# A change to a kernel

A Trainium2 kernel in raw Bass. Each change is traced through the code before it is run; then its result is given, and at the end why.

## The inputs

From the reference program:

~~~python
kernel_name = 'mk_lm_tower_d1_tok_ids256_r4_ca94a4'
~~~

The reference program's inputs, by name, type and shape:

~~~text
x: int32 [2, 1024]
L0_tok_embedding: float32 [32000, 64]
L0_tok_gates: float32 [32000]
L0_attn_ln_g: float32 [64]
L0_attn_ln_b: float32 [64]
L0_attn_w1: float32 [64, 64]
L0_attn_b1: float32 [64]
L0_attn_w2: float32 [64, 64]
L0_attn_b2: float32 [64]
L0_attn_w3: float32 [64, 64]
L0_attn_b3: float32 [64]
L0_attn_down_w: float32 [64, 128]
L0_attn_down_b: float32 [64]
L0_attn_hconv_w: float32 [64, 64, 3]
L0_attn_hconv_b: float32 [64]
L0_attn_f_inproj: float32 [2, 256, 64]
L0_attn_f_convw: float32 [2, 128, 4]
L0_attn_f_convb: float32 [2, 128]
L0_attn_f_xproj: float32 [2, 36, 128]
L0_attn_f_dtw: float32 [2, 128, 4]
L0_attn_f_dtb: float32 [2, 128]
L0_attn_f_Alog: float32 [2, 128, 16]
L0_attn_f_D: float32 [2, 128]
L0_attn_f_outw: float32 [2, 64, 128]
L0_attn_f_rms: float32 [2, 64]
L0_attn_b_inproj: float32 [2, 256, 64]
L0_attn_b_convw: float32 [2, 128, 4]
L0_attn_b_convb: float32 [2, 128]
L0_attn_b_xproj: float32 [2, 36, 128]
L0_attn_b_dtw: float32 [2, 128, 4]
L0_attn_b_dtb: float32 [2, 128]
L0_attn_b_Alog: float32 [2, 128, 16]
L0_attn_b_D: float32 [2, 128]
L0_attn_b_outw: float32 [2, 64, 128]
L0_attn_b_rms: float32 [2, 64]
L0_ffn_gate_w: float32 [64, 64]
L0_ffn_lattice_weights: float32 [64, 64, 64]
L0_ffn_out_w: float32 [64, 64]
L0_ffn_out_b: float32 [64]
L0_ffn_ln_g: float32 [64]
L0_ffn_ln_b: float32 [64]
~~~

## The kernel

This version passes the check below. Parts that the changes do not touch are left out, as marked.

~~~python
from contextlib import ExitStack
import concourse.bass as bass
from concourse import mybir
F32 = mybir.dt.float32
F32R = mybir.dt.float32r
I32 = mybir.dt.int32
U32 = mybir.dt.uint32
ALU = mybir.AluOpType
ACT = mybir.ActivationFunctionType
AX_X = mybir.AxisListType.X
P = 128
V, D = 32000, 64
NB, T = 2, 1024
J = T // P
NC = NB * J
HALF = NC // 2 * D
DI, NS, TAPS, RANK = 128, 16, 4, 4
GR = P // NS
NG = DI // GR
H = 512
BLOCKS = 4
STEPS = 2 * NG
E, TOPK = 64, 6
ES, DS = 16, 8
NE, ND = E // ES, D // DS
NZ = NB * NE * ND
EPS = 1e-5
GATE_L = 1e9
BIG = 3.0e38
LOG_MOST = 80.0
WX, WZ, CW, XB, XC, X4, DTW = 0, 128, 256, 512, 640, 768, 896
RMS, CONVB, DTB, WPACK = 1024, 1025, 1026, 1027
RES = NG + 1
IDN, SUM, ONE, IOTA, CEPS, C1, CPACK = 0, 128, 256, 384, 448, 449, 450
SEL, SELE, SPACK = 0, 1024, 1536
W1, W2, W3, DOWN, GATEW, OUTW, HCONV = 0, 64, 128, 192, 256, 320, 384
LNG, LNB, B1, HB, MPACK = 576, 577, 578, 579, 580
R_B2, R_DOWNB, R_LNG, R_LNB, R_B3, R_OUTB, R_FG, R_FB = range(8)
DA_RING, U_RING, DTA_RING, HC_RING, H_RING = 2, 3, 8, 8, 8
# ... lines 40 to 48 stand in the diff
def step_no(unit, s):
    return 2 * STEPS * unit[0] + STEPS * unit[1] + s
def unit_no(unit):
    return 2 * unit[0] + unit[1]
def prep_no(unit, kind, k=0):
    i, b = unit
    if kind == K_MS:
        if isinstance(i, int) and unit == (0, 0):
            return k + 1
        i, b = (i, 0) if b else (i - 1, 1)
    first = 0 if b else 1
    at = {K_XI: 2 * k, K_Z: 2 * k + 1, K_DT: 4, K_DP: 4 + first + k, K_MS: 6 + first + k,
          K_BC: 8 + first + k}[kind]
    if isinstance(i, int) and (i, b) == (BLOCKS - 1, 1) and kind == K_BC:
        at -= 2
    return 2 + PER_BLOCK * i + 13 * b + at + 1
def x_at(i, b):
    return (NB * (i % 2) + b) * T
def x_no(slot, b, half):
    return 4 * slot + 2 * b + half + 1
def factor_steps(cur, nxt, s):
    def until(x):
# ... lines 71 to 77 stand in the diff
        prepare((0, 0), s)
        if s >= CUT:
            normalise((0, 1), s)
    for s in range(-AHEAD, CUT):
        slot((0, 0), None, (0, 1), s)
        if s >= 0:
            prepare((0, 1), s)
    def rest_of_block(i, last):
        for s in range(CUT, STEPS):
            slot((i, 0), None, (i, 1), s)
            prepare((i, 1), s)
            if not last:
                normalise((i + 1, 0), s)
        for s in range(STEPS):
            slot((i, 1), (i, 0), None if last else (i + 1, 0), s)
            if not last:
# ... lines 94 to 103 stand in the diff
def tower_kernel(nc, ids, table, wpack, outw, res, consts, spack, mpack, rows, lattice, out):
    with ExitStack() as ctx:
        def sb(name, shape, dt=F32):
            return ctx.enter_context(nc.sbuf_tensor(name, shape, dt))
        def sem(name):
            return ctx.enter_context(nc.semaphore(name))
        stack = [sb(f"stack{b}", [P, 4 * T], F32R) for b in range(NB)]
        hi, lo = sb("hi", [P, T], F32R), sb("lo", [P, T], F32R)
        sel = sb("sel", [P, SPACK], F32R)
        bank = [ctx.enter_context(nc.psum_tensor(f"bank{i}", [P, H], F32)) for i in range(8)]
        da_bank, u_bank, y_bank, p_bank = bank[0:2], bank[2:5], bank[5:7], bank[7]
        cst = sb("cst", [P, CPACK])
        mix = sb("mix", [P, MPACK])
# ... lines 117 to 128 left out
        hn = sb("hn", [P, NC * D])
        x2 = sb("x2", [P, NC * D])
# ... lines 131 to 135 left out
        small = sb("small", [P, 12 * NC])
        top8 = sb("top8", [P, NC * 8])
        arena = sb("arena", [P, ARENA])
        place = [0]
        def cut(n):
            place[0] += n
# ... lines 142 to 174 stand in the diff
        def stat(n):
            return small[:, n * NC:(n + 1) * NC]
        def spread(ap, n=D):
# ... lines 178 to 183 stand in the diff
            "ids_in", "cst_in", "mix_in", "row_in", "res_in", "lat_in"))
        w_in, outw_in, shifted = sem("w_in"), sem("outw_in"), sem("shifted")
        hi_moved, lo_moved = sem("hi_moved"), sem("lo_moved")
        sel_in, sel_done = sem("sel_in"), sem("sel_done")
        idx_step, gathered, hard_step = sem("idx_step"), sem("gathered"), sem("hard_step")
        tanh_done, h_done = sem("tanh_done"), sem("h_done")
        ln_step, ln_square, ln_rstd, ln_log = sem("ln_step"), sem("ln_square"), sem("ln_rstd"), sem("ln_log")
# ... lines 191 to 193 left out
        x_ready, x_squared, r_ready = sem("x_ready"), sem("x_squared"), sem("r_ready")
        xn_ready, w_scaled, xi_ready, z_ready = sem("xn_ready"), sem("w_scaled"), sem("xi_ready"), sem("z_ready")
        prep_mm, prep_read = sem("prep_mm"), sem("prep_read")
        dt_abs, dt_exp, dt_log, dt_made, u_made, hi_made, lo_made = (sem(n) for n in (
            "dt_abs", "dt_exp", "dt_log", "dt_made", "u_made", "hi_made", "lo_made"))
        da_mm, u_mm, dta_ready = sem("da_mm"), sem("u_mm"), sem("dta_ready")
# ... lines 200 to 241 stand in the diff
            sp.dma_start(idx_i[:, :], ids.rearrange("b (p j) -> p b j", j=J)).then_inc(ids_in, 16)
            sp.dma_start(cst[:, :], consts).then_inc(cst_in, 16)
            sp.dma_start(mix[:, :], mpack).then_inc(mix_in, 16)
            sp.dma_start(row[:, :], rows).then_inc(row_in, 16)
# ... lines 246 to 266 left out
            with sp.Fori(0, BLOCKS - 1) as i:
                moves((i, 1), (i + 1, 0))
                sp.wait_ge(prep_read, prep_no((i, 1), K_BC, 3))
                sp.dma_start(wraw[:, :], wpack[bass.ds(i * P + P, P), :]).then_inc(w_in, 16)
                moves((i + 1, 0), (i + 1, 1))
# ... lines 272 to 284 stand in the diff
            pool.wait_ge(idx_step, 5)
            for c in range(NC):
                nc.gpsimd.indirect_dma_start(
                    tok[:, c * (D + 1):(c + 1) * (D + 1)], None, table[:, :],
                    bass.IndirectOffsetOnAxis(ap=idx_u[:, c:c + 1], axis=0)).then_inc(gathered, 16)
            def slot(cur, prev, nxt, s):
# ... lines 291 to 300 left out
            def normalise(unit, s):
                i, b = unit
                w = unit_no(unit)
                if s == 23:
                    pool.wait_ge(r_ready, w + 1)
                    if not isinstance(i, int) or w > 0:
                        last = (i, 0) if b else (i - 1, 1)
# ... lines 308 to 310 left out
            def prepare(unit, s):
                b, w = unit[1], unit_no(unit)
                if s == 18:
                    pool.wait_ge(dt_log, w + 1)
                    nc.gpsimd.tensor_tensor(dl, dl, scr_c, ALU.add).then_inc(dt_made, 1)
# ... lines 316 to 327 stand in the diff
            def norm(n, src, sq):
                act.wait_ge(ln_step, 5 * n + 3)
                nc.scalar.activation(sq, src, ACT.Square).then_inc(ln_square, 1)
                act.wait_ge(ln_step, 5 * n + 4)
# ... lines 332 to 337 stand in the diff
            nc.scalar.copy(sel[:, :], sel_raw).then_inc(sel_done, 1)
            act.wait_ge(gathered, 16 * NC)
            nc.scalar.activation(stat(3), tiles(tok, D + 1)[:, :, D], ACT.Tanh).then_inc(tanh_done, 1)
# ... lines 341 to 427 left out
            def factor(unit, t):
# ... lines 429 to 439 left out
                    act.wait_ge(scan_done, n + 1 - DTA_RING)
                nc.scalar.activation(dta[t % DTA_RING], da_bank[t % DA_RING][:, :], ACT.Exp,
                                     scale=a_cur[:, g:g + 1]).then_inc(dta_ready, 1)
# ... lines 443 to 473 stand in the diff
                nc.vector.tensor_reduce(stat(4), tiles(src), AX_X, ALU.add).then_inc(ln_step, 1)
                dve.wait_ge(ln_step, 5 * n + 1)
                nc.vector.tensor_scalar(stat(5), stat(4), -1.0 / D, None, ALU.mult).then_inc(ln_step, 1)
                dve.wait_ge(ln_step, 5 * n + 2)
                nc.vector.tensor_tensor(tiles(cen), tiles(src), spread(stat(5)), ALU.add).then_inc(ln_step, 1)
                dve.wait_ge(ln_square, n + 1)
# ... lines 480 to 485 stand in the diff
            nc.vector.tensor_scalar(idx_g[:, :], idx_f[:, :], 0.0, float(V), ALU.is_lt, ALU.mult).then_inc(idx_step, 1)
            dve.wait_ge(idx_step, 2)
            nc.vector.tensor_tensor(idx_f[:, :], idx_f[:, :], idx_g[:, :], ALU.add).then_inc(idx_step, 1)
# ... lines 489 to 592 left out
            def slot(cur, prev, nxt, s):
# ... lines 594 to 614 left out
                if s == 22 and cur is not None:
                    add_out(cur, 0)
                if s == 4 and prev is not None:
# ... lines 618 to 713 stand in the diff
            def turn(src, q, made):
                for m in range(4):
                    c = 4 * q + m
                    last = nc.tensor.transpose(bank[q][0:D, m * P:(m + 1) * P], src[:, c * D:(c + 1) * D], ident)
                last.then_inc(made, 1)
# ... lines 719 to 804 left out
            def sum_states(unit, t0):
# ... lines 806 to 808 left out
                if k0 == 0:
                    if not (isinstance(unit[0], int) and unit_no(unit) == 0):
                        last = (unit[0], 0) if unit[1] else (unit[0] - 1, 1)
# ... lines 812 to 817 stand in the diff
                        after = nxt if kind != K_MS else (nxt[0] + 1, 0) if nxt[1] else (nxt[0], 1)
                        pe.wait_ge(prep_read, prep_no(after, kind, 1))
                for k in range(k0, k0 + 4):
                    q, m = divmod(group_of(k), 4)
                    last = nc.tensor.matmul(y_bank[half][32 * q:32 * q + 32, :],
# ... lines 823 to 831 left out
            def slot(cur, prev, nxt, s):
# ... lines 833 to 852 left out
                if s == 2 and prev is not None:
                    sum_states(prev, STEPS - 4)
                if s == 21 and cur is not None:
# ... lines 856 to 907 stand in the diff
                    pe.wait_ge(z_dve, dve_z.index(m) + 1)
# ... lines 909 to 926 stand in the diff
    for a in range(2):
        r = slice(a * D, (a + 1) * D)
        pack[r, WX:WX + DI] = inproj[:DI].T
# ... lines 930 to 996 left out
~~~

## The check

Each version is built for the chip and then run in the instruction-level simulator with its race detector on. The run must end, and the outputs must be finite and agree with the reference within bounds. A version can fail by a data race, a semaphore race, a deadlock, NaN or inf, wrong values, a read of memory that it has not written, or a refusal by the build. The simulator fills memory that was never written with NaN and refuses most reads of bytes that still belong to an earlier tile. The race detector takes semaphore waits and drains, with what follows from them, as order. Queue order serves between TensorE's matmuls and transposes, except in the row-tile case below; on another engine it does not order a compute instruction's write after an earlier compute instruction's read, whatever the distance. It also counts as data races, when nothing orders them, two engines on one PSUM bank and 32-partition quadrant, reads included; two matmuls from different row tiles of one tiling mode into one bank and quadrant; and two Pool instructions in which different Q7 cores both read or both write the same 16 partitions, the cores being counted from each operand's start partition. A wait on an engine's compute instruction covers its earlier compute instructions. Most reads of SBUF or PSUM bytes last written under another tensor's name are refused, padding included.

## Change 1, to the kernel above

~~~diff
--- before.py
+++ after.py
@@ -40,9 +40,11 @@
 AHEAD = 4
 LEAD = {5: 1, 6: 2, 7: 2, 8: 1, 15: 1, 16: 2, 17: 2, 18: 1}
 CUT = 9
+CLOSE = 7
 PER_BLOCK = 25
 ARENA = 34000
 ZRING = 6
+END = 12
 K_XI, K_Z, K_DT, K_DP, K_MS, K_BC = range(6)
 def group_of(k):
     return (k % 4) * 4 + k // 4
@@ -71,7 +73,7 @@
         return x + AHEAD + LEAD.get(x, 0)
     first = until(s - 1) + 1 if s > -AHEAD else 0
     return [(u, t % STEPS) for t in range(first, until(s) + 1) for u in ((cur if t < STEPS else nxt),) if u is not None]
-def run_slots(loop, slot, prepare, normalise):
+def run_slots(loop, slot, prepare, normalise, close):
     for s in range(CUT, STEPS):
         normalise((0, 0), s)
     for s in range(STEPS):
@@ -94,10 +96,14 @@
                 prepare((i + 1, 0), s)
                 if s >= CUT:
                     normalise((i + 1, 1), s)
+            elif s >= CLOSE:
+                close(0, s - CLOSE)
         for s in range(CUT):
             slot(None if last else (i + 1, 0), (i, 1), None if last else (i + 1, 1), s)
             if not last:
                 prepare((i + 1, 1), s)
+            else:
+                close(0, s + STEPS - CLOSE)
     with loop(0, BLOCKS - 1) as i:
         rest_of_block(i, False)
     rest_of_block(BLOCKS - 1, True)
@@ -142,33 +148,35 @@
             assert place[0] <= 45600
             return arena[:, place[0] - n:place[0]]
         xs = cut(2 * NB * T)
+        after_xs = place[0]
         xn2 = cut(T + 4)
         scr_a, scr_b, scr_c, scr_r = cut(T), cut(T), cut(T), cut(T)
-        after_xs = place[0]
-        xi = [cut(T) for _ in range(NB)]
-        sz = [cut(T) for _ in range(NB)]
         dl, uu = cut(T), cut(T)
-        brep = [cut(T) for _ in range(NB)]
-        crep = [cut(T) for _ in range(NB)]
+        xi, sz, brep, crep = [cut(T)], [cut(T)], [cut(T)], [cut(T)]
+        after_spare = place[0]
+        for tensor in (xi, sz, brep, crep):
+            tensor.append(cut(T))
+        before_steps = place[0]
         hcr = [cut(H) for _ in range(HC_RING)]
         yz = [cut(H) for _ in range(2)]
         dta = [cut(H) for _ in range(DTA_RING)]
         hst_all = cut(H_RING * H)
         hst = [hst_all[:, k * H:(k + 1) * H] for k in range(H_RING)]
-        place[0] = after_xs
+        place[0] = before_steps
         work_a, work_b, feat_t, x1p = cut(T), cut(T), cut(NB * T), cut(NB * (T + 2))
-        xcat = cut(NB * T)
         tok = cut(NC * (D + 1))
         sel_raw = cut(SPACK)
-        place[0] = 0
-        xrep, srep = cut(ND * NB * T), cut(NE * NB * T)
-        zring_all = cut(ZRING * T)
-        zring = [zring_all[:, k * T:(k + 1) * T] for k in range(ZRING)]
+        place[0] = after_xs
         lat = cut(NE * ND * D)
-        x3, lat_t = cut(T), xrep[:, 0:T]
-        x3_t = zring_all[0:D, 0:2 * T]
-        rest_of_gate, chosen, weighed = (srep[:, k * T:(k + 1) * T] for k in range(3))
-        ffn_a, ffn_b = hn[:, :], x2[:, :]
+        c_cat, c_feat = [cut(T) for _ in range(NB)], [cut(T) for _ in range(NB)]
+        c_a, c_b, c_rest, c_weighed, c_x = ([cut(J * D) for _ in range(NB)] for _ in range(5))
+        assert place[0] <= after_spare
+        c_mean = [hn[:, b * J * D:(b + 1) * J * D] for b in range(NB)]
+        c_gate = [x2[:, b * J * D:(b + 1) * J * D] for b in range(NB)]
+        srep = [xs[:, k * T:(k + 1) * T] for k in range(NE)]
+        place[0] = after_spare
+        xrep = [cut(T) for _ in range(ND)]
+        zring = [cut(T) for _ in range(ZRING)]
         x_stack, gate_stack = stack[0][:, 0:2 * T], stack[0][:, 2 * T:4 * T]
         def tiles(ap, w=D):
             return ap.rearrange("p (c d) -> p c d", d=w)
@@ -178,6 +186,10 @@
             return ap.unsqueeze(2).to_broadcast([P, NC, n])
         def row_of(n, tiles_=NC):
             return row[:, n * D:(n + 1) * D].unsqueeze(1).to_broadcast([P, tiles_, D])
+        def stat_of(b, n):
+            return small[:, n * NC + b * J:n * NC + (b + 1) * J]
+        def of_tile(ap):
+            return ap.unsqueeze(2).to_broadcast([P, J, D])
         def halves(ap):
             return [ap[:, 0:HALF], ap[:, HALF:2 * HALF]]
         ids_in, cst_in, mix_in, row_in, res_in, lat_in = (sem(n) for n in (
@@ -200,42 +212,37 @@
         last_saved = sem("last_saved")
         bx_done, scan_done, hc_done, hc_summed = sem("bx_done"), sem("scan_done"), sem("hc_done"), sem("hc_summed")
         yd_done, yz_done, out_mm = sem("yd_done"), sem("yz_done"), sem("out_mm")
-        cat_done, down_made, down_step = sem("cat_done"), sem("down_made"), sem("down_step")
+        cat_act, cat_dve, down_made, down_step = sem("cat_act"), sem("cat_dve"), sem("down_made"), sem("down_step")
         q_turned, q_kept, y3_made = sem("q_turned"), sem("q_kept"), sem("y3_made")
         x3_turned, x3_kept, gate_made, gate_step = sem("x3_turned"), sem("x3_kept"), sem("gate_made"), sem("gate_step")
-        gate_exp, rep_made = sem("gate_exp"), sem("rep_made")
+        gate_exp, rep_made, rep_kept = sem("gate_exp"), sem("rep_made"), sem("rep_kept")
         gate_turned, gate_high, gate_low = sem("gate_turned"), sem("gate_high"), sem("gate_low")
         x3_high, x3_low = sem("x3_high"), sem("x3_low")
-        rep_act, rep_dve = sem("rep_act"), sem("rep_dve")
         z_dve, z_pool, z_used = sem("z_dve"), sem("z_pool"), sem("z_used")
-        lat_act, lat_dve, proj_made, end_step = sem("lat_act"), sem("lat_dve"), sem("proj_made"), sem("end_step")
+        lat_kept, proj_made, end_step = sem("lat_kept"), sem("proj_made"), sem("end_step")
         top_done, out_ready, stored = sem("top_done"), sem("out_ready"), sem("stored")
-        x3_v, gate_v = tiles(x3), tiles(ffn_b)
-        pool_z = [n for n in range(NZ) if n % 3 == 2]
-        dve_z = [n for n in range(NZ) if n % 3 != 2]
-        REP_ORDER = [(part, q) for b in range(NB)
-                     for part in (0, *range(NE, NE + ND), *range(1, NE)) for q in (2 * b, 2 * b + 1)]
-        NREP = len(REP_ORDER)
-        REP_BANKS = 6
-        REP_DVE = [r for r in range(NREP) if r % 3 == 2]
-        REP_ACT = [r for r in range(NREP) if r % 3 != 2]
-        def spread_until(eng, r):
-            eng.wait_ge(rep_act, sum(k < r for k in REP_ACT))
-            eng.wait_ge(rep_dve, sum(k < r for k in REP_DVE))
-        def spread_ready(eng, m):
-            b, n = divmod(m, NE * ND)
+        NZB = NZ // NB
+        pool_z = [m for m in range(NZ) if (m % 2 == 1 if m < NZB else m % 3 == 2)]
+        dve_z = [m for m in range(NZ) if m not in pool_z]
+        SPREAD_AT = {0: [(0, 0), (0, NE), (0, NE + 1)], 7: [(0, 1)], 14: [(0, 2)], 21: [(0, 3)],
+                     NZB: [(1, NE + 6), (1, NE + 7), (1, 0), (1, 1)], NZB + 8: [(1, 2)], NZB + 16: [(1, 3)]}
+        for k in range(6):
+            SPREAD_AT[k + 1] = [(0, NE + k + 2)]
+            SPREAD_AT[26 + k] = [(1, NE + k)]
+        SPREADS = [part for m in sorted(SPREAD_AT) for part in SPREAD_AT[m]]
+        REP_BANKS = 5
+        def factors(m):
+            b, n = divmod(m, NZB)
             ei, di = divmod(n, ND)
-            spread_until(eng, 2 * (b * (NE + ND) + (di + 2 if ei == 0 else ND + ei + 1)))
-        def factors(m):
-            b, n = divmod(m, NE * ND)
-            ei, di = divmod(n, ND)
-            return (xrep[:, (NB * di + b) * T:(NB * di + b + 1) * T],
-                    srep[:, (NB * ei + b) * T:(NB * ei + b + 1) * T])
-        def rep_dst(r):
-            part, q = REP_ORDER[r]
-            base = srep[:, part * NB * T:(part + 1) * NB * T] if part < NE else \
-                xrep[:, (part - NE) * NB * T:(part - NE + 1) * NB * T]
-            return base[:, q * H:(q + 1) * H]
+            after = max(SPREADS.index((b, NE + di)), SPREADS.index((b, ei))) + 1
+            return xrep[di], srep[ei], 2 * after
+        def products_until(eng, m):
+            if sum(k < m for k in dve_z):
+                eng.wait_ge(z_dve, sum(k < m for k in dve_z))
+            if sum(k < m for k in pool_z):
+                eng.wait_ge(z_pool, sum(k < m for k in pool_z))
+        def second_bank(b, k):
+            return bank[5] if b or k > 16 else bank[6]
         block = ctx.enter_context(nc.Block())
         @block.sync
         def _(sp):
@@ -272,13 +279,14 @@
                 sp.wait_ge(out_mm, 4 * i + 4)
                 sp.dma_start(out_w[:, :], outw[bass.ds(i * P + P, P), :]).then_inc(outw_in, 16)
             moves((BLOCKS - 1, 1), None)
-            sp.wait_ge(cat_done, 4)
-            sp.wait_ge(down_made, 2)
+            sp.wait_ge(lo_moved, 64 * 2 * BLOCKS)
+            sp.wait_ge(hi_moved, 64 * 2 * BLOCKS)
+            sp.wait_ge(prep_read, prep_no((BLOCKS - 1, 1), K_BC, 3))
+            sp.wait_ge(yz_done, 4 * BLOCKS - 2)
             sp.dma_start(lat, lattice).then_inc(lat_in, 16)
-            sp.wait_ge(out_ready, 1)
             for b in range(NB):
-                sp.dma_start(out[b].rearrange("(p j) d -> p (j d)", j=J), ffn_a[:, b * J * D:(b + 1) * J * D]) \
-                    .then_inc(stored, 16)
+                sp.wait_ge(out_ready, b + 1)
+                sp.dma_start(out[b].rearrange("(p j) d -> p (j d)", j=J), c_mean[b]).then_inc(stored, 16)
             sp.wait_ge(stored, 32)
         @block.gpsimd
         def _(pool):
@@ -316,12 +324,13 @@
                 if s == 20:
                     pool.wait_ge(dt_made, w + 1)
                     nc.gpsimd.tensor_tensor(uu, dl, xi[b], ALU.mult).then_inc(u_made, 1)
-            run_slots(pool.Fori, slot, prepare, normalise)
-            for n in pool_z:
-                spread_ready(pool, n)
-                if n >= ZRING:
-                    pool.wait_ge(z_used, n + 1 - ZRING)
-                nc.gpsimd.tensor_tensor(zring[n % ZRING], *factors(n), ALU.mult).then_inc(z_pool, 1)
+            run_slots(pool.Fori, slot, prepare, normalise, lambda b, k: None)
+            for m in pool_z:
+                x, scores, after = factors(m)
+                pool.wait_ge(rep_kept, after)
+                if m >= ZRING:
+                    pool.wait_ge(z_used, m + 1 - ZRING)
+                nc.gpsimd.tensor_tensor(zring[m % ZRING], x, scores, ALU.mult).then_inc(z_pool, 1)
         @block.scalar
         def _(act):
             eps, one = cst[:, CEPS:CEPS + 1], cst[:, C1:C1 + 1]
@@ -332,6 +341,15 @@
                 nc.scalar.activation(stat(1), stat(0), ACT.Ln, bias=eps, scale=1.0 / D).then_inc(ln_log, 1)
                 act.wait_ge(ln_log, n + 1)
                 nc.scalar.activation(stat(2), stat(1), ACT.Exp, scale=-0.5).then_inc(ln_rstd, 1)
+            def deviation(n, b):
+                act.wait_ge(ln_step, 5 * n + 4)
+                nc.scalar.activation(stat_of(b, 1), stat_of(b, 0), ACT.Ln, bias=eps, scale=1.0 / D) \
+                    .then_inc(ln_log, 1)
+                act.wait_ge(ln_log, n + 1)
+                nc.scalar.activation(stat_of(b, 2), stat_of(b, 1), ACT.Exp, scale=-0.5).then_inc(ln_rstd, 1)
+            def square(n, src, sq):
+                act.wait_ge(ln_step, 5 * n + 3)
+                nc.scalar.activation(sq, src, ACT.Square).then_inc(ln_square, 1)
             act.wait_ge(a_capped, 1)
             nc.scalar.activation(alog[:, :], alog[:, :], ACT.Exp).then_inc(a_exp, 1)
             act.wait_ge(sel_in, 16)
@@ -443,31 +461,67 @@
             def slot(cur, prev, nxt, s):
                 for unit, t in factor_steps(cur, nxt, s):
                     factor(unit, t)
-            run_slots(act.Fori, slot, prepare, normalise)
-            act.wait_ge(x_ready, x_no(BLOCKS + 1, 1, 1))
-            for b in range(NB):
-                nc.scalar.copy(xcat[0:D, b * T:(b + 1) * T],
-                               xs[0:D, x_at(0, b):x_at(0, b) + T]).then_inc(cat_done, 1)
-            norm(2, work_a, work_b)
-            for q in range(4):
-                act.wait_ge(q_turned, q + 1)
-                nc.scalar.copy(feat_t[0:D, q * H:(q + 1) * H], bank[q][0:D, :]).then_inc(q_kept, 1)
-            norm(3, x3, ffn_a)
-            for q in range(4):
-                act.wait_ge(x3_turned, q + 1)
-                nc.scalar.copy(x3_t[:, q * H:(q + 1) * H], bank[q][0:D, :]).then_inc(x3_kept, 1)
-                nc.scalar.copy(x_stack[0:D, q * H:(q + 1) * H], bank[q][0:D, :]).then_inc(x3_high, 1)
-            act.wait_ge(gate_step, 3)
-            nc.scalar.activation(ffn_a, ffn_a, ACT.Exp).then_inc(gate_exp, 1)
-            for q in range(4):
-                act.wait_ge(gate_turned, q + 1)
-                nc.scalar.copy(gate_stack[0:D, q * H:(q + 1) * H], bank[q][0:D, :]).then_inc(gate_high, 1)
-            for r in REP_ACT:
-                act.wait_ge(rep_made, r + 1)
-                nc.scalar.copy(rep_dst(r), bank[r % REP_BANKS][:, :]).then_inc(rep_act, 1)
-            act.wait_ge(z_used, NZ)
-            nc.scalar.copy(lat_t[:, 0:H], bank[6][:, :]).then_inc(lat_act, 1)
-            norm(4, ffn_a, ffn_b)
+            def close(b, k):
+                n = 2 + 2 * b
+                if k == 0:
+                    act.wait_ge(x_ready, x_no(BLOCKS + 1, b, 1))
+                    act.wait_ge(prep_read, prep_no((BLOCKS - 1, 1), K_BC, 3))
+                    nc.scalar.copy(c_cat[b][0:D, :], xs[0:D, x_at(0, b):x_at(0, b) + T]).then_inc(cat_act, 1)
+                if k == 5:
+                    square(n, c_a[b], c_b[b])
+                if k == 7:
+                    deviation(n, b)
+                if k == 12:
+                    for half, src in enumerate((p_bank, second_bank(b, k))):
+                        act.wait_ge(q_turned, 2 * b + half + 1)
+                        nc.scalar.copy(c_feat[b][0:D, half * H:(half + 1) * H], src[0:D, :]).then_inc(q_kept, 1)
+                if k == 17:
+                    square(n + 1, c_x[b], c_mean[b])
+                if k == 19:
+                    deviation(n + 1, b)
+                if k == 22:
+                    for half, src in enumerate((p_bank, second_bank(b, k))):
+                        act.wait_ge(x3_turned, 2 * b + half + 1)
+                        nc.scalar.copy(c_feat[b][0:D, half * H:(half + 1) * H], src[0:D, :]).then_inc(x3_kept, 1)
+                        cols = slice((2 * b + half) * H, (2 * b + half + 1) * H)
+                        nc.scalar.copy(x_stack[0:D, cols], src[0:D, :]).then_inc(x3_high, 1)
+                if k == 27:
+                    act.wait_ge(gate_step, 9 * b + 2)
+                    nc.scalar.activation(c_mean[b], c_mean[b], ACT.Exp).then_inc(gate_exp, 1)
+                if k == 31:
+                    for half, src in enumerate((p_bank, second_bank(b, k))):
+                        act.wait_ge(gate_turned, 2 * b + half + 1)
+                        cols = slice((2 * b + half) * H, (2 * b + half + 1) * H)
+                        nc.scalar.copy(gate_stack[0:D, cols], src[0:D, :]).then_inc(gate_high, 1)
+            def end(b, k):
+                if k == 1:
+                    act.wait_ge(z_used, NZB * (b + 1))
+                    nc.scalar.copy(c_feat[b][:, 0:H], bank[6 + b][:, :]).then_inc(lat_kept, 1)
+                if k == 6:
+                    square(6 + b, c_a[b], c_b[b])
+                if k == 8:
+                    deviation(6 + b, b)
+            run_slots(act.Fori, slot, prepare, normalise, close)
+            close(1, 0)
+            for m in range(NZ + END):
+                for b, part in SPREAD_AT.get(m, ()):
+                    dst = srep[part] if part < NE else xrep[part - NE]
+                    if (b, part) == (0, 0):
+                        act.wait_ge(cat_act, 2)
+                        act.wait_ge(cat_dve, 2)
+                    if b:
+                        products_until(act, (part + 1) * ND if part < NE else NZB - ND + part - NE + 1)
+                    for half in range(2):
+                        r_ = 2 * SPREADS.index((b, part)) + half
+                        act.wait_ge(rep_made, r_ + 1)
+                        nc.scalar.copy(dst[:, half * H:(half + 1) * H], bank[r_ % REP_BANKS][:, :]) \
+                            .then_inc(rep_kept, 1)
+                if m < NZB:
+                    close(1, m + 1)
+                if NZB <= m < NZB + END:
+                    end(0, m - NZB)
+                if m >= NZ:
+                    end(1, m - NZ)
         @block.vector
         def _(dve):
             def norm(n, src, cen, sq, dst):
@@ -480,6 +534,18 @@
                 nc.vector.tensor_reduce(stat(0), tiles(sq), AX_X, ALU.add).then_inc(ln_step, 1)
                 dve.wait_ge(ln_rstd, n + 1)
                 nc.vector.tensor_tensor(tiles(dst), tiles(cen), spread(stat(2)), ALU.mult).then_inc(ln_step, 1)
+            def centre(n, b, src, cen):
+                nc.vector.tensor_reduce(stat_of(b, 4), tiles(src), AX_X, ALU.add).then_inc(ln_step, 1)
+                dve.wait_ge(ln_step, 5 * n + 1)
+                nc.vector.tensor_scalar(stat_of(b, 5), stat_of(b, 4), -1.0 / D, None, ALU.mult).then_inc(ln_step, 1)
+                dve.wait_ge(ln_step, 5 * n + 2)
+                nc.vector.tensor_tensor(tiles(cen), tiles(src), of_tile(stat_of(b, 5)), ALU.add).then_inc(ln_step, 1)
+            def sum_squares(n, b, sq):
+                dve.wait_ge(ln_square, n + 1)
+                nc.vector.tensor_reduce(stat_of(b, 0), tiles(sq), AX_X, ALU.add).then_inc(ln_step, 1)
+            def scale(n, b, cen, dst):
+                dve.wait_ge(ln_rstd, n + 1)
+                nc.vector.tensor_tensor(tiles(dst), tiles(cen), of_tile(stat_of(b, 2)), ALU.mult).then_inc(ln_step, 1)
             dve.wait_ge(ids_in, 16)
             nc.vector.tensor_copy(idx_f[:, :], idx_i[:, :]).then_inc(idx_step, 1)
             dve.wait_ge(idx_step, 1)
@@ -618,96 +684,145 @@
                     finish(prev, 1)
                 if s == 6 and prev is not None:
                     add_out(prev, 1)
-            run_slots(dve.Fori, slot, prepare, lambda unit, s: None)
-            dve.wait_ge(x_ready, x_no(BLOCKS + 1, 1, 1))
-            for b in range(NB):
-                nc.vector.tensor_copy(xcat[D:2 * D, b * T:(b + 1) * T],
-                                      xs[0:D, x_at(1, b):x_at(1, b) + T][:, ::-1]) \
-                    .then_inc(cat_done, 1)
-            for q in range(2):
-                dve.wait_ge(down_made, q + 1)
-                last = nc.vector.tensor_tensor(tiles(halves(work_b)[q]), tiles(bank[q][:, :]), row_of(R_DOWNB, J),
-                                               ALU.add).then_inc(down_step, 1)
-            dve.wait_ge(down_step, 2)
-            norm(2, work_b, work_a, work_b, work_b)
-            dve.wait_ge(ln_step, 15)
-            nc.vector.tensor_tensor(tiles(work_a), tiles(work_b), row_of(R_LNG), ALU.mult).then_inc(down_step, 1)
-            dve.wait_ge(down_step, 3)
-            nc.vector.tensor_tensor(tiles(work_b), tiles(work_a), row_of(R_LNB), ALU.add).then_inc(down_step, 1)
-            dve.wait_ge(down_step, 4)
-            nc.vector.tensor_tensor(work_a, work_b, x2[:, :], ALU.mult).then_inc(down_step, 1)
-            nc.vector.tensor_tensor(tiles(hn[:, :]), tiles(hn[:, :]), row_of(R_B3), ALU.add).then_inc(down_step, 1)
-            dve.wait_ge(down_step, 6)
-            nc.vector.tensor_tensor(h[:, :], h[:, :], hn[:, :], ALU.add).then_inc(down_step, 1)
-            dve.wait_ge(down_step, 7)
-            for q in range(2):
-                dve.wait_ge(y3_made, q + 1)
-                nc.vector.tensor_tensor(halves(h)[q], halves(h)[q], bank[4 + q][:, :], ALU.add).then_inc(down_step, 1)
-            dve.wait_ge(down_step, 9)
-            norm(3, h[:, :], x3, ffn_a, x3)
-            for q in range(4):
-                dve.wait_ge(x3_high, q + 1)
-                nc.vector.tensor_tensor(x_stack[D:2 * D, q * H:(q + 1) * H], bank[q][0:D, :],
-                                        x_stack[0:D, q * H:(q + 1) * H].bitcast(F32), ALU.subtract).then_inc(x3_low, 1)
-            for q in range(2):
-                dve.wait_ge(gate_made, q + 1)
-                nc.vector.tensor_copy(halves(ffn_b)[q], bank[4 + q][:, :]).then_inc(gate_step, 1)
-            dve.wait_ge(gate_step, 2)
-            for c in range(NC):
-                last = nc.vector.max(top8[:, 8 * c:8 * c + 8], ffn_b[:, c * D:(c + 1) * D])
-            last.then_inc(top_done, 1)
-            dve.wait_ge(top_done, 1)
-            top_v = top8[:, :].rearrange("p (c k) -> p c k", k=8)
-            nc.vector.tensor_tensor(tiles(ffn_a), gate_v, top_v[:, :, 0:1].to_broadcast([P, NC, D]), ALU.subtract) \
-                .then_inc(gate_step, 1)
-            dve.wait_ge(gate_step, 3)
-            nc.vector.memset(top_v[:, :, TOPK:8], BIG).then_inc(gate_step, 1)
-            dve.wait_ge(gate_step, 4)
-            for c in range(NC):
-                last = nc.vector.match_replace(rest_of_gate[:, c * D:(c + 1) * D], top8[:, 8 * c:8 * c + 8],
-                                               ffn_b[:, c * D:(c + 1) * D], -BIG)
-            last.then_inc(gate_step, 1)
-            dve.wait_ge(gate_step, 5)
-            nc.vector.tensor_tensor(chosen, rest_of_gate, ffn_b, ALU.not_equal).then_inc(gate_step, 1)
-            dve.wait_ge(gate_step, 6)
-            dve.wait_ge(gate_exp, 1)
-            nc.vector.tensor_tensor(weighed, chosen, ffn_a, ALU.mult).then_inc(gate_step, 1)
-            dve.wait_ge(gate_step, 7)
-            nc.vector.tensor_reduce(stat(9), tiles(weighed), AX_X, ALU.add).then_inc(gate_step, 1)
-            dve.wait_ge(gate_step, 8)
-            nc.vector.reciprocal(stat(10), stat(9)).then_inc(gate_step, 1)
-            dve.wait_ge(gate_step, 9)
-            nc.vector.tensor_tensor(gate_v, tiles(weighed), spread(stat(10)), ALU.mult).then_inc(gate_step, 1)
-            for q in range(4):
-                dve.wait_ge(gate_high, q + 1)
-                nc.vector.tensor_tensor(gate_stack[D:2 * D, q * H:(q + 1) * H], bank[q][0:D, :],
-                                        gate_stack[0:D, q * H:(q + 1) * H].bitcast(F32), ALU.subtract) \
-                    .then_inc(gate_low, 1)
-            for r in REP_DVE:
-                dve.wait_ge(rep_made, r + 1)
-                nc.vector.tensor_copy(rep_dst(r), bank[r % REP_BANKS][:, :]).then_inc(rep_dve, 1)
-            for n in dve_z:
-                spread_ready(dve, n)
-                if n >= ZRING:
-                    dve.wait_ge(z_used, n + 1 - ZRING)
-                nc.vector.tensor_tensor(zring[n % ZRING], *factors(n), ALU.mult).then_inc(z_dve, 1)
-            dve.wait_ge(z_used, NZ)
-            nc.vector.tensor_copy(lat_t[:, H:2 * H], bank[7][:, :]).then_inc(lat_dve, 1)
-            nc.vector.tensor_tensor(x3_v, x3_v, row_of(R_OUTB), ALU.add).then_inc(end_step, 1)
-            dve.wait_ge(end_step, 1)
-            for q in range(4):
-                cols = slice(q * HALF // 2, (q + 1) * HALF // 2)
-                dve.wait_ge(proj_made, q + 1)
-                nc.vector.tensor_tensor(ffn_b[:, cols], x3[:, cols], bank[2 + q][:, 0:HALF // 2], ALU.add) \
-                    .then_inc(end_step, 1)
-            dve.wait_ge(end_step, 5)
-            norm(4, ffn_b, ffn_a, ffn_b, x3)
-            dve.wait_ge(ln_step, 25)
-            nc.vector.tensor_tensor(tiles(ffn_b), x3_v, row_of(R_FG), ALU.mult).then_inc(end_step, 1)
-            dve.wait_ge(end_step, 6)
-            nc.vector.tensor_tensor(tiles(x3), tiles(ffn_b), row_of(R_FB), ALU.add).then_inc(end_step, 1)
-            dve.wait_ge(end_step, 7)
-            nc.vector.tensor_tensor(ffn_a, x3, h[:, :], ALU.add).then_inc(out_ready, 1)
+            def close(b, k):
+                mine = slice(b * J * D, (b + 1) * J * D)
+                n, d0, g0 = 2 + 2 * b, 7 * b, 9 * b
+                if k == 0:
+                    dve.wait_ge(x_ready, x_no(BLOCKS + 1, b, 1))
+                    dve.wait_ge(prep_read, prep_no((BLOCKS - 1, 1), K_BC, 3))
+                    nc.vector.tensor_copy(c_cat[b][D:2 * D, :], xs[0:D, x_at(1, b):x_at(1, b) + T][:, ::-1]) \
+                        .then_inc(cat_dve, 1)
+                if k == 2:
+                    dve.wait_ge(down_made, b + 1)
+                    nc.vector.tensor_tensor(tiles(c_b[b]), tiles(p_bank[:, :]), row_of(R_DOWNB, J), ALU.add) \
+                        .then_inc(down_step, 1)
+                if k == 3:
+                    dve.wait_ge(down_step, d0 + 1)
+                    centre(n, b, c_b[b], c_a[b])
+                if k == 4:
+                    nc.vector.tensor_tensor(tiles(hn[:, mine]), tiles(hn[:, mine]), row_of(R_B3, J), ALU.add) \
+                        .then_inc(down_step, 1)
+                if k == 5:
+                    dve.wait_ge(down_step, d0 + 2)
+                    nc.vector.tensor_tensor(h[:, mine], h[:, mine], hn[:, mine], ALU.add).then_inc(down_step, 1)
+                if k == 6:
+                    sum_squares(n, b, c_b[b])
+                if k == 8:
+                    scale(n, b, c_a[b], c_b[b])
+                    dve.wait_ge(ln_step, 5 * n + 5)
+                    nc.vector.tensor_tensor(tiles(c_a[b]), tiles(c_b[b]), row_of(R_LNG, J), ALU.mult) \
+                        .then_inc(down_step, 1)
+                if k == 9:
+                    dve.wait_ge(down_step, d0 + 4)
+                    nc.vector.tensor_tensor(tiles(c_b[b]), tiles(c_a[b]), row_of(R_LNB, J), ALU.add) \
+                        .then_inc(down_step, 1)
+                if k == 10:
+                    dve.wait_ge(down_step, d0 + 5)
+                    nc.vector.tensor_tensor(c_a[b], c_b[b], x2[:, mine], ALU.mult).then_inc(down_step, 1)
+                if k == 14:
+                    dve.wait_ge(y3_made, b + 1)
+                    nc.vector.tensor_tensor(h[:, mine], h[:, mine], p_bank[:, :], ALU.add).then_inc(down_step, 1)
+                if k == 15:
+                    dve.wait_ge(down_step, d0 + 7)
+                    centre(n + 1, b, h[:, mine], c_x[b])
+                if k == 18:
+                    sum_squares(n + 1, b, c_mean[b])
+                if k == 20:
+                    scale(n + 1, b, c_x[b], c_x[b])
+                if k == 23:
+                    for half, src in enumerate((p_bank, second_bank(b, k))):
+                        cols = slice((2 * b + half) * H, (2 * b + half + 1) * H)
+                        dve.wait_ge(x3_high, 2 * b + half + 1)
+                        nc.vector.tensor_tensor(x_stack[D:2 * D, cols], src[0:D, :], x_stack[0:D, cols].bitcast(F32),
+                                                ALU.subtract).then_inc(x3_low, 1)
+                top = top8[:, b * J * 8:(b + 1) * J * 8]
+                top_v = top.rearrange("p (c k) -> p c k", k=8)
+                if k == 25:
+                    dve.wait_ge(gate_made, b + 1)
+                    nc.vector.tensor_copy(c_gate[b], p_bank[:, :]).then_inc(gate_step, 1)
+                    dve.wait_ge(gate_step, g0 + 1)
+                    for c in range(J):
+                        last = nc.vector.max(top[:, 8 * c:8 * c + 8], c_gate[b][:, c * D:(c + 1) * D])
+                    last.then_inc(top_done, 1)
+                if k == 26:
+                    dve.wait_ge(top_done, b + 1)
+                    nc.vector.tensor_tensor(tiles(c_mean[b]), tiles(c_gate[b]),
+                                            top_v[:, :, 0:1].to_broadcast([P, J, D]), ALU.subtract) \
+                        .then_inc(gate_step, 1)
+                    dve.wait_ge(gate_step, g0 + 2)
+                    nc.vector.memset(top_v[:, :, TOPK:8], BIG).then_inc(gate_step, 1)
+                    dve.wait_ge(gate_step, g0 + 3)
+                    for c in range(J):
+                        last = nc.vector.match_replace(c_rest[b][:, c * D:(c + 1) * D], top[:, 8 * c:8 * c + 8],
+                                                       c_gate[b][:, c * D:(c + 1) * D], -BIG)
+                    last.then_inc(gate_step, 1)
+                if k == 27:
+                    dve.wait_ge(gate_step, g0 + 4)
+                    nc.vector.tensor_tensor(c_b[b], c_rest[b], c_gate[b], ALU.not_equal).then_inc(gate_step, 1)
+                if k == 28:
+                    dve.wait_ge(gate_step, g0 + 5)
+                    dve.wait_ge(gate_exp, b + 1)
+                    nc.vector.tensor_tensor(c_weighed[b], c_b[b], c_mean[b], ALU.mult).then_inc(gate_step, 1)
+                    dve.wait_ge(gate_step, g0 + 6)
+                    nc.vector.tensor_reduce(stat_of(b, 9), tiles(c_weighed[b]), AX_X, ALU.add).then_inc(gate_step, 1)
+                if k == 29:
+                    dve.wait_ge(gate_step, g0 + 7)
+                    nc.vector.reciprocal(stat_of(b, 10), stat_of(b, 9)).then_inc(gate_step, 1)
+                    dve.wait_ge(gate_step, g0 + 8)
+                    nc.vector.tensor_tensor(tiles(c_gate[b]), tiles(c_weighed[b]), of_tile(stat_of(b, 10)),
+                                            ALU.mult).then_inc(gate_step, 1)
+                if k == 32:
+                    for half, src in enumerate((p_bank, second_bank(b, k))):
+                        cols = slice((2 * b + half) * H, (2 * b + half + 1) * H)
+                        dve.wait_ge(gate_high, 2 * b + half + 1)
+                        nc.vector.tensor_tensor(gate_stack[D:2 * D, cols], src[0:D, :],
+                                                gate_stack[0:D, cols].bitcast(F32), ALU.subtract) \
+                            .then_inc(gate_low, 1)
+            def end(b, k):
+                mine = slice(b * J * D, (b + 1) * J * D)
+                e0, n = 5 * b, 6 + b
+                if k == 0:
+                    nc.vector.tensor_tensor(tiles(c_x[b]), tiles(c_x[b]), row_of(R_OUTB, J), ALU.add) \
+                        .then_inc(end_step, 1)
+                if k == 4:
+                    dve.wait_ge(end_step, e0 + 1)
+                    for half, src in enumerate((bank[6 + b], bank[5])):
+                        cols = slice(half * HALF // 2, (half + 1) * HALF // 2)
+                        dve.wait_ge(proj_made, 2 * b + half + 1)
+                        nc.vector.tensor_tensor(c_rest[b][:, cols], c_x[b][:, cols], src[:, 0:HALF // 2], ALU.add) \
+                            .then_inc(end_step, 1)
+                if k == 5:
+                    dve.wait_ge(end_step, e0 + 3)
+                    centre(n, b, c_rest[b], c_a[b])
+                if k == 7:
+                    sum_squares(n, b, c_b[b])
+                if k == 9:
+                    scale(n, b, c_a[b], c_b[b])
+                    dve.wait_ge(ln_step, 5 * n + 5)
+                    nc.vector.tensor_tensor(tiles(c_rest[b]), tiles(c_b[b]), row_of(R_FG, J), ALU.mult) \
+                        .then_inc(end_step, 1)
+                if k == 10:
+                    dve.wait_ge(end_step, e0 + 4)
+                    nc.vector.tensor_tensor(tiles(c_a[b]), tiles(c_rest[b]), row_of(R_FB, J), ALU.add) \
+                        .then_inc(end_step, 1)
+                if k == 11:
+                    dve.wait_ge(end_step, e0 + 5)
+                    nc.vector.tensor_tensor(c_mean[b], c_a[b], h[:, mine], ALU.add).then_inc(out_ready, 1)
+            run_slots(dve.Fori, slot, prepare, lambda unit, s: None, close)
+            close(1, 0)
+            for m in range(NZ + END):
+                if m in dve_z:
+                    x, scores, after = factors(m)
+                    dve.wait_ge(rep_kept, after)
+                    if m >= ZRING:
+                        dve.wait_ge(z_used, m + 1 - ZRING)
+                    nc.vector.tensor_tensor(zring[m % ZRING], x, scores, ALU.mult).then_inc(z_dve, 1)
+                if m < NZB:
+                    close(1, m + 1)
+                if NZB <= m < NZB + END:
+                    end(0, m - NZB)
+                if m >= NZ:
+                    end(1, m - NZ)
         @block.tensor
         def _(pe):
             ident = cst[:, IDN:IDN + P]
@@ -812,6 +927,8 @@
                         pe.wait_ge(x_ready, x_no(last[0] + 2, last[1], half))
                     if isinstance(unit[0], int) and unit == (BLOCKS - 1, 1):
                         pe.wait_ge(prep_read, prep_no(unit, K_BC, 3))
+                        if half == 1:
+                            pe.wait_ge(q_kept, 2)
                     else:
                         nxt = (unit[0] + 1, 0) if unit[1] else (unit[0], 1)
                         kind = K_Z if half == 0 else K_DP if isinstance(nxt[0], int) and nxt == (BLOCKS - 1, 1) else K_MS
@@ -856,52 +973,64 @@
                     out_product(cur, 0)
                 if s == 5 and prev is not None:
                     out_product(prev, 1)
-            run_slots(pe.Fori, slot, prepare, normalise)
-            pe.wait_ge(cat_done, 4)
-            xcat_v = xcat.rearrange("p (b t j) -> p b j t", b=NB, j=J)
-            for q in range(2):
-                for m in range(J):
-                    last = nc.tensor.matmul(bank[q][:, m * D:(m + 1) * D], xcat_v[:, q, m, :],
-                                            mix[:, DOWN:DOWN + D], start=True, stop=True)
-                last.then_inc(down_made, 1)
-            pe.wait_ge(down_step, 5)
-            for q in range(4):
-                turn(work_a, q, q_turned)
-            for q in range(2):
-                pe.wait_ge(q_kept, 2 * q + 2)
-                for m in range(J):
-                    c = J * q + m
-                    last = nc.tensor.matmul(bank[4 + q][:, m * D:(m + 1) * D], feat_t[0:D, c * P:(c + 1) * P],
-                                            mix[0:D, W3:W3 + D], start=True, stop=True)
-                last.then_inc(y3_made, 1)
-            pe.wait_ge(ln_step, 20)
-            for q in range(4):
-                turn(x3, q, x3_turned)
-            for q in range(2):
-                pe.wait_ge(x3_kept, 2 * q + 2)
-                for m in range(J):
-                    c = J * q + m
-                    last = nc.tensor.matmul(bank[4 + q][:, m * D:(m + 1) * D], x3_t[0:D, c * P:(c + 1) * P],
-                                            mix[0:D, GATEW:GATEW + D], start=True, stop=True)
-                last.then_inc(gate_made, 1)
-            pe.wait_ge(gate_step, 10)
-            pe.wait_ge(x3_low, 4)
-            for q in range(4):
-                turn(ffn_b, q, gate_turned)
-            pe.wait_ge(gate_low, 4)
-            for r in range(NREP):
-                part, q = REP_ORDER[r]
-                if r >= REP_BANKS:
-                    spread_until(pe, r + 1 - REP_BANKS)
-                if part < NE:
-                    first, src = SELE + part * P, gate_stack
-                else:
-                    first, src = SEL + (part - NE) * P, x_stack
-                nc.tensor.matmul(bank[r % REP_BANKS][:, :], sel[:, first:first + P], src[:, q * H:(q + 1) * H],
-                                 start=True, stop=True).then_inc(rep_made, 1)
-            pe.wait_ge(lat_in, 16)
-            for m in range(NZ):
-                b, n = divmod(m, NE * ND)
+            def turn_batch(src, b, k, made):
+                for half, dst in enumerate((p_bank, second_bank(b, k))):
+                    for m in range(4):
+                        c = 4 * half + m
+                        last = nc.tensor.transpose(dst[0:D, m * P:(m + 1) * P], src[:, c * D:(c + 1) * D], ident)
+                    last.then_inc(made, 1)
+            def close(b, k):
+                if k == 1:
+                    pe.wait_ge(cat_act, b + 1)
+                    pe.wait_ge(cat_dve, b + 1)
+                    if b == 0:
+                        pe.wait_ge(prep_read, prep_no((BLOCKS - 1, 1), K_BC, 3))
+                    else:
+                        pe.wait_ge(gate_low, 2)
+                    cat_v = c_cat[b].rearrange("p (t j) -> p j t", j=J)
+                    for m in range(J):
+                        last = nc.tensor.matmul(p_bank[:, m * D:(m + 1) * D], cat_v[:, m, :],
+                                                mix[:, DOWN:DOWN + D], start=True, stop=True)
+                    last.then_inc(down_made, 1)
+                if k == 11:
+                    pe.wait_ge(down_step, 7 * b + 6)
+                    turn_batch(c_a[b], b, k, q_turned)
+                if k == 13:
+                    pe.wait_ge(q_kept, 2 * b + 2)
+                    for m in range(J):
+                        last = nc.tensor.matmul(p_bank[:, m * D:(m + 1) * D], c_feat[b][0:D, m * P:(m + 1) * P],
+                                                mix[0:D, W3:W3 + D], start=True, stop=True)
+                    last.then_inc(y3_made, 1)
+                if k == 21:
+                    if b == 0:
+                        pe.wait_ge(x_ready, x_no(BLOCKS + 1, 1, 0))
+                    pe.wait_ge(ln_step, 5 * (3 + 2 * b) + 5)
+                    turn_batch(c_x[b], b, k, x3_turned)
+                if k == 24:
+                    pe.wait_ge(x3_kept, 2 * b + 2)
+                    pe.wait_ge(x3_low, 2 * b + 1)
+                    for m in range(J):
+                        last = nc.tensor.matmul(p_bank[:, m * D:(m + 1) * D], c_feat[b][0:D, m * P:(m + 1) * P],
+                                                mix[0:D, GATEW:GATEW + D], start=True, stop=True)
+                    last.then_inc(gate_made, 1)
+                if k == 30:
+                    pe.wait_ge(gate_step, 9 * b + 9)
+                    pe.wait_ge(x3_low, 2 * b + 2)
+                    turn_batch(c_gate[b], b, k, gate_turned)
+            def end(b, k):
+                if k == 3:
+                    pe.wait_ge(lat_kept, b + 1)
+                    if b:
+                        pe.wait_ge(end_step, 3)
+                    for half, dst in enumerate((bank[6 + b], bank[5])):
+                        r_ = slice(half * D, (half + 1) * D)
+                        for m in range(4):
+                            last = nc.tensor.matmul(dst[:, m * D:(m + 1) * D], c_feat[b][r_, m * P:(m + 1) * P],
+                                                    mix[r_, OUTW:OUTW + D], start=True, stop=True)
+                        last.then_inc(proj_made, 1)
+            run_slots(pe.Fori, slot, prepare, normalise, close)
+            def use_product(m):
+                b, n = divmod(m, NZB)
                 if m in pool_z:
                     pe.wait_ge(z_pool, pool_z.index(m) + 1)
                 else:
@@ -909,18 +1038,34 @@
                 for half in range(2):
                     last = nc.tensor.matmul(bank[6 + b][half * D:(half + 1) * D, :], lat[:, n * D:(n + 1) * D],
                                             zring[m % ZRING][:, half * H:(half + 1) * H],
-                                            start=(n == 0), stop=(n == NE * ND - 1), tile_position=(0, half * D))
+                                            start=(n == 0), stop=(n == NZB - 1), tile_position=(0, half * D))
                 last.then_inc(z_used, 1)
-            pe.wait_ge(lat_act, 1)
-            pe.wait_ge(lat_dve, 1)
-            for q in range(4):
-                b, half = divmod(q, 2)
-                r_ = slice(half * D, (half + 1) * D)
-                for m in range(4):
-                    first = b * H + m * P
-                    last = nc.tensor.matmul(bank[2 + q][:, m * D:(m + 1) * D], lat_t[r_, first:first + P],
-                                            mix[r_, OUTW:OUTW + D], start=True, stop=True)
-                last.then_inc(proj_made, 1)
+            pe.wait_ge(x_ready, x_no(BLOCKS + 1, 1, 1))
+            pe.wait_ge(x3_low, 2)
+            pe.wait_ge(gate_low, 2)
+            pe.wait_ge(lat_in, 16)
+            for m in range(NZ + END):
+                for b, part in SPREAD_AT.get(m, ()):
+                    if (b, part) == (1, NE):
+                        pe.wait_ge(x3_low, 4)
+                    if (b, part) == (1, 0):
+                        pe.wait_ge(gate_low, 4)
+                    first, src = (SELE + part * P, gate_stack) if part < NE else (SEL + (part - NE) * P, x_stack)
+                    for half in range(2):
+                        r_ = 2 * SPREADS.index((b, part)) + half
+                        if r_ >= REP_BANKS:
+                            pe.wait_ge(rep_kept, r_ + 1 - REP_BANKS)
+                        q = 2 * b + half
+                        nc.tensor.matmul(bank[r_ % REP_BANKS][:, :], sel[:, first:first + P],
+                                         src[:, q * H:(q + 1) * H], start=True, stop=True).then_inc(rep_made, 1)
+                if m < NZB:
+                    close(1, m + 1)
+                if 1 <= m <= NZ:
+                    use_product(m - 1)
+                if NZB <= m < NZB + END:
+                    end(0, m - NZB)
+                if m >= NZ:
+                    end(1, m - NZ)
 def _block_weights(np, w, l):
     inproj, convw, xproj = w["inproj"][l], w["convw"][l], w["xproj"][l]
     pack = np.zeros((P, WPACK), np.float32)
~~~

### Trace

1. Hunks in order.
- Constants: `CLOSE = 7`, `END = 12`.
- `run_slots` takes `close`; batch 0's closing work runs inside the last unit's slots.
- Arena: the closing buffers move below `after_spare`, `xrep`/`zring` above it, opening temporaries to `before_steps`; `srep` becomes `xs`.
- Helpers `stat_of`, `of_tile`.
- Semaphores: `cat_act`, `cat_dve`, `rep_kept`, `lat_kept` replace five. `SPREAD_AT`, `factors`, `products_until`, `second_bank` are new.
- SP: earlier `lat` load, store per batch. Pool: products wait on `rep_kept`.
- ACT, DVE, PE: `close(b, k)`, `end(b, k)` and one loop over m. `sum_states` gains `pe.wait_ge(q_kept, 2)`.

2. Arena sums. `xs` ends at 4096, `xn2` 5124, four `scr` 9220, `dl`/`uu` 11268, first `xi..crep` 15364 (`after_spare`), second set 19460 (`before_steps`), `hcr` 23556, `yz` 24580, `dta` 28676, `hst` 32772, below 34000. Opening buffers run 19460 to 28184. Closing: `lat` 6144, `c_cat` 8192, `c_feat` 10240, five pairs of 512 to 15360, and `assert place[0] <= after_spare` holds by four. `xrep` ends at 23556, `zring` at 29700. All fit.

3. Opening overlay: can `dta` (24580 on) hit `tok` or `sel_raw` while they are read? ACT writes `dta` only after `da_mm`, which rests on the prepared unit and so on the opening's DVE and PE work. A wait on an engine's compute instruction covers its earlier compute instructions. `hcr` and `yz` come later still. The exact waits of the opening are left out.

4. Closing overlay. `close(0, 0)` comes at s = 7, after `add_out(prev, 1)` at s = 6. ACT waits `x_no(5, 0, 1)` = 22 and the final `prep_read`. `c_cat` covers `scr_a..scr_c`, `c_feat` covers `scr_c`, `scr_r`, `dl`; `c_a` covers `uu`; `c_b..c_x` cover `xi[0]`, `sz[0]`, `brep[0]`, `crep[0]`. Unit (3,0) is finished then, and preparation of (3,1), which made `uu`, ended a loop earlier. Unit (3,1) keeps the second set, above 15364. Does `finish` use a `scr` buffer for (3,1)? That body is left out; no printed line shows it.

5. `lat` DMA into 4096..6144 waits `lo_moved` and `hi_moved` 64*8 = 512, final `prep_read`, and `yz_done` 14, two per unit for seven units. PE waits `lat_in` 16 before the products. Closed.

6. PSUM in `close(0)`. `p_bank` (7) is first written at k = 1 after the final `prep_read`. k = 11 (s = 18) turns into banks 7 and 6. Does that break `y_bank[1]`, bank 6, of unit (3,1)? Its first half-1 group now waits `q_kept` 2, the ACT reads of k = 12 (s = 19). `sum_states(prev, STEPS - 4)` at s = 2 puts group 28 at slot 34, suggesting group 16 at slot 22. Old data of (3,0) in bank 6 was read before x_ready 22. At k = 21 (s = 28) bank 5 is taken after `x_no(5, 1, 0)` = 23, which follows `add_out(cur, 0)` at s = 22. Closed, with `out_product`'s bank hidden; the waits on x_ready at a half's first group point to the y banks.

7. Rewrites of bank 7: k = 13 waits `q_kept` 2b+2; k = 21 waits ln_step 5*(3+2b)+5, after the k = 14 read; k = 24 waits `x3_kept` 2b+2, which covers the half-0 `x3_high` before it on ACT, and `x3_low` 2b+1; k = 30 waits gate_step 9b+9 and `x3_low` 2b+2, freeing bank 5 too. Batch 1 starts after `gate_low` 2. Every reader is covered.

8. Counters. `down_step` per batch: k 2, 4, 5, 8, 9, 10, 14 give 1..7; waits 1, 2, 4, 5, 6, 7 match. `gate_step`: copy 1, subtract 2, memset 3, match 4, unequal 5, weighed 6, reduce 7, reciprocal 8, gate 9; ACT's 9b+2 and PE's 9b+9 match. `ln_step` gives five per norm for n = 2,3 | 4,5 | 6 | 7, in queue order. `end_step`: 1, 2, 3, 4, 5. No wait can be met by another engine's increment.

9. DVE hazards on its own queue. k = 8 writes `c_b` after ln_rstd, which rests on the sum that read it; `c_a` is rewritten after 5n+5. k = 14 rewrites `h` after y3_made, which rests on down_step 6 and so on the k = 5 write. `c_mean` (`hn`) is written by ACT after ln_step 5*(n+1)+3, past the k = 5 read; `c_gate` (`x2`) at k = 25, past k = 10. The memset waits the maximum's reader. These close.

10. `x_stack`/`gate_stack` lie in `stack[0]`, while (3,1) reads `stack[1]`. ACT writes after `x3_turned`, a PE instruction behind the (3,0) matmuls. Closed.

11. Spreads. The keys are 0, 1..6, 7, 14, 21, 26..31, 32, 40, 48: no collision, 24 parts. Product 2 needs (0,6), at m = 1; product 8 needs (0,1), at 7; product 56 needs (1,3), at 48. `srep[0]` overwrites `xs` after `cat_act` 2 and `cat_dve` 2, so both `c_cat` pairs are made and `xs` is read. That same wait follows x_ready 24, hence all of (3,1): `xi[1]..crep[1]`, `hcr`, `yz`, `dta`, `hst` are done, and `zring` writers inherit it through `rep_kept`.

12. Batch 1 overwrites: `xrep[di]` waits products below 25+di, the last batch-0 user being 24+di; `srep[ei]` waits 8*(ei+1). Both exact. The bank ring of five waits `rep_kept` r-4, with one reader, ACT.

13. Deadlock at a middle trip, m = 10. PE's k = 11 waits down_step 13 from DVE at m = 9; DVE's even product 8 waits z_used 3, issued by PE at m = 3. At m = 32 ACT waits products up to 31; Pool's 31 waits z_used 26 from PE at m = 26. In `run_slots`, each `close` wait on another engine's closing step points to a smaller k, and ACT's `dta` look-ahead at s = 17 (t = 23) needs scan 15. No cycle.

14. Last trips. Bank 7 accumulates from `use_product(32)` at m = 33, after PE's `gate_low` 4 at m = 32. `end(0)`: ACT copies bank 6 after z_used 32; PE projects into banks 6 and 5 at m = 35. The halves sit on row tiles 0 and 64 but in different banks; the Trainium skill's PSUM page says different row tiles must not share a bank at once. `end(1)` waits end_step 3, both batch-0 reads, before reusing bank 5. The store waits `out_ready` b+1. Token halves agree: 4*64 = 256 = `HALF // 2`.

15. Operands. Pool multiplies SBUF only. Each added VectorE instruction has at most one PSUM tensor input, respecting the PSUM page's limit; the split subtracts one SBUF from one PSUM operand.

16. Forecast: no fault found. The riskiest access is bank 6 lent to batch 0's transpose during unit (3,1), closed by `pe.wait_ge(q_kept, 2)`; the remaining doubt is the hidden `finish` over the `scr` bytes. A pass is expected.

Verdict before the run: it passes the check (chance of passing: 77 in 100).

### Result

The version passed the check.

## Why change 1 passed

A near version failed with a data race:

~~~text
RaceCondition: Single-core race (core 0)
WRITE(arena) without proper synchronization with prior op READ(arena) which is PE instruction #43, but this WRITE is only synchronized with PE instructions through #42.
Prior Instruction I-3667 :  PE Matmult out=[dt.float32@bank4_set:[[512, 64], [1, 512]]] in=[dt.float32@arena_set+9218:[[34000, 64], [1, 512]], dt.float32@mix_set+384:[[580, 64], [1, 64]]] start_tensor_calc=True stop_tensor_calc=False tile_size=(64, 64) tile_position=(0, 0) 
[cut]
~~~

From that version to this one:

~~~diff
--- before.py
+++ after.py
@@ -157,4 +157,5 @@
         for tensor in (xi, sz, brep, crep):
             tensor.append(cut(T))
+        before_steps = place[0]
         hcr = [cut(H) for _ in range(HC_RING)]
         yz = [cut(H) for _ in range(2)]
@@ -162,5 +163,5 @@
         hst_all = cut(H_RING * H)
         hst = [hst_all[:, k * H:(k + 1) * H] for k in range(H_RING)]
-        place[0] = after_xs
+        place[0] = before_steps
         work_a, work_b, feat_t, x1p = cut(T), cut(T), cut(NB * T), cut(NB * (T + 2))
         tok = cut(NC * (D + 1))
~~~

The easiest place to break was the arena overlay. The change moves `after_xs` from 9220 down to 4096, directly behind `xs`, for the closing buffers. The opening temporaries used to start at that name's old value, 9220, above `xn2` and the four `scr` buffers.

The near version still had `place[0] = after_xs`. That puts `work_a` at 4096, `feat_t` at 6144 and `x1p` at 8192, with batch 1's part at 8192 + 1026 = 9218. The message names a PE matmul that reads `arena_set+9218` with `mix_set+384`, which is `HCONV`. Its 512 columns meet the last two of `scr_r` (8196 to 9220) and the first 510 of `dl`. The message does not name the writer; a write of one of these two is likely. It was ordered only after PE instruction 42, while the read is 43. The deciding rule, from the check and the message, is that a compute write on another engine than the read needs a wait or a drain, or what follows from them, covering the earlier read.

Here `before_steps = place[0]` and `place[0] = before_steps` start the opening at 19460, with `x1p` at 23556 to 25608. Of the unit loops' buffers, the opening's now share bytes only with `hcr`, `yz` and `dta`; the closing `xrep` and `zring` also lie over them. The exact waits of the opening are left out; the passing run shows that the detector found them ordered on that run.

On a chip. No chip run of this version is shown, and a pass in the simulator leaves that open.

The trace in hindsight. The forecast was right. Step 3 decided the place, with step 2's sums, which recount correctly. It names `tok` and `sel_raw` under `dta`; `x1p` also lies over `yz`, `dta[0]`, `dta[1]` and four columns of `dta[2]`, which it did not test. It also did not see that reusing `after_xs` for the opening was the danger; step 16 ranks bank 6 as riskiest instead.

One detail is false: step 1 lists `factors` as new, but the diff shows that the earlier version already had a helper of that name, which the change rewrites. Nothing rests on it.

Step 3 rested on left-out opening waits, step 4 on the unprinted `finish` and preparation, step 6 on unprinted slot bodies and `out_product`'s bank. The pass settles these doubts for the simulator: no race was reported on the `scr` bytes or on banks 5 and 6.

To carry over. When a change moves a named arena offset, recompute every overlay that starts from that name, and check each new overlap for a wait that covers the last read, matmul operands included.
